# A change to a kernel

A Trainium2 kernel in raw Bass. Each change is traced through the code before it is run; then its result is given, and at the end why.

## The inputs

From the reference program:

~~~python
kernel_name = 'mk_adaln_d2_jaxref_r8_fe24c0'
~~~

The reference program's inputs, by name, type and shape:

~~~text
L0_attn_x: float32 [4, 1024, 128]
L0_attn_W_attn: float32 [128, 384]
L0_attn_b_attn: float32 [384]
L0_attn_W_proj: float32 [128, 128]
L0_attn_b_proj: float32 [128]
L0_ffn_gate_w: float32 [8, 128]
L0_ffn_experts_gate_up: float32 [8, 352, 128]
L0_ffn_experts_down: float32 [8, 128, 176]
L0_ffn_shared_gate_w: float32 [352, 128]
L0_ffn_shared_up_w: float32 [352, 128]
L0_ffn_shared_down_w: float32 [128, 352]
L0_ffn_shared_expert_gate_w: float32 [1, 128]
L0_c: float32 [4, 128]
L0_wmod: float32 [128, 768]
L1_attn_in_W: float32 [128, 128]
L1_attn_in_b: float32 [128]
L1_attn_log_dt: float32 [128]
L1_attn_C: float32 [128, 32, 2]
L1_attn_log_A_real: float32 [128, 32]
L1_attn_A_imag: float32 [128, 32]
L1_attn_D_skip: float32 [128]
L1_attn_glu_W: float32 [256, 128]
L1_attn_glu_b: float32 [256]
L1_attn_out_W: float32 [128, 128]
L1_attn_out_b: float32 [128]
L1_ffn_Wg: float32 [8, 128]
L1_ffn_W1: float32 [8, 352, 128]
L1_ffn_W2: float32 [8, 352, 128]
L1_ffn_W3: float32 [8, 128, 352]
L1_c: float32 [4, 128]
L1_wmod: float32 [128, 768]
~~~

## The kernel

This version passes the check below. Parts that the changes do not touch are left out, as marked.

~~~python
from contextlib import ExitStack
import numpy as np
import concourse.bass as bass
from concourse import mybir
F32 = mybir.dt.float32
BF16 = mybir.dt.bfloat16
U32 = mybir.dt.uint32
ALU = mybir.AluOpType
ACT = mybir.ActivationFunctionType
AX = mybir.AxisListType
P = 128
NB, T, C = 4, 1024, 128
TOK = NB * T
NT = TOK // P
TPB = T // P
ST = 512
NH, HD = 16, 8
HQ = 4
# ... lines 19 to 21 left out
KR = TERMS * HD
# ... lines 23 to 35 left out
def after(eng, sem, n):
    if not (isinstance(n, int) and n <= 0):
        eng.wait_ge(sem, n)
# ... lines 39 to 50 left out
    def __init__(self, eng, sem, base=0):
        self.eng, self.sem, self.base, self.n = eng, sem, base, 0
# ... lines 53 to 60 left out
        ins = v.bn_stats(st[:, u, :], x[:, u, :])
# ... lines 62 to 72 left out
        ins = v.bn_stats(st[:, t, :], w.x[:, t, :])
# ... lines 74 to 83 left out
        sb = lambda n, s, t=F32: ctx.enter_context(nc.sbuf_tensor(n, s, t))
        ps = lambda n, s, t=F32: ctx.enter_context(nc.psum_tensor(n, s, t))
        sem = lambda n: semaphore_of(nc, ctx, n)
# ... lines 87 to 130 left out
            def _(pool):
                pool.memset(w.empty[:], 0.0).then_inc(zero_set, 1)
                pool.memset(spare[:], 0.0).then_inc(zero_set, 1)
                pool.wait_ge(zero_set, 2)
                for k, rows in enumerate((w.empty, spare)):
                    pool.iota(rows[:, :, C:C + 1].bitcast(U32), pattern=[[P, NE], [0, 1]], base=2 * TOK + k * NE * P,
                              channel_multiplier=1).then_inc(zero_set, 1)
            @block.scalar
            def _(act):
                act.wait_ge(c_in, 64)
                nc.scalar.activation(csS[:], csT[:], ACT.Silu).then_inc(silu_done, 1)
                act.wait_ge(st_step, 8)
                nc.scalar.activation(w.t1[:], w.t1[:], ACT.Sqrt).then_inc(root_done, 1)
                s4_exponentials(act)
# ... lines 145 to 193 left out
            def _(pe):
                pe.wait_ge(silu_done, 1)
                for l in range(2):
                    for j in range(6):
                        ins = nc.tensor.matmul(mps[:, l, j, :], wm[:, l, j * C:(j + 1) * C], csS[:, l, :], start=True, stop=True)
                ins.then_inc(cols_ps, 1)
                pe.wait_ge(cols_done, 1)
                for rnd, comps in enumerate(((2, 5), (3, 4), (0, 1))):
                    pe.wait_ge(gate_out, rnd)
                    for l in range(2):
                        for a, j in enumerate(comps):
                            for b in range(NB):
                                ins = nc.tensor.matmul(gps[:, 2 * l + a, b, :], csB[:, l * NB + b, :], wm[:, l, j * C:(j + 1) * C],
                                                       start=True, stop=True)
                    ins.then_inc(gate_ps, 1)
                pe.wait_ge(perm_done, 1)
                for a in range(2):
                    ins = nc.tensor.transpose(pb[:, 2 * a:2 * a + 2], bperm[:, a, :], w.ident[0:2, 0:2])
                ins.then_inc(bias_ps, 1)
                s4_transposes(pe)
def qkv_phase(nc, w, d):
    with ExitStack() as ctx:
        sb = lambda n, s, t=F32: ctx.enter_context(nc.sbuf_tensor(n, s, t))
        ps = lambda n, s, t=F32: ctx.enter_context(nc.psum_tensor(n, s, t))
        sem = lambda n: semaphore_of(nc, ctx, n)
# ... lines 219 to 231 left out
        NS = 2 * NB
        with nc.Block() as block:
# ... lines 234 to 290 left out
            def _(pe):
                def project(b, u):
                    s = 2 * b + u
                    pe.wait_ge(h_done, s + 1)
                    for n in range(4):
                        after(pe, qk_out, 4 * (s - 1) + n + 1)
                        nc.tensor.matmul(pq[:, n, :], w.wqk[:, n, :], hT[u][:], start=True, stop=True).then_inc(qk_ps, 1)
                    after(pe, v_out, s - 1)
                    for j in range(4):
                        ins = nc.tensor.matmul(pv[:, u, j * C:(j + 1) * C], hT[u][:, j * C:(j + 1) * C],
                                               w.wqkv[:, 2 * C:3 * C], start=True, stop=True)
                    ins.then_inc(v_ps, 1)
                def transpose(b, u):
                    s = 2 * b + u
                    pe.wait_ge(norm_done, s + 1)
                    after(pe, h_done, s - 1)
                    for j in range(4):
                        ins = nc.tensor.transpose(pT[:, u, j * C:(j + 1) * C], xn[u][:, j, :], w.ident[:])
                    ins.then_inc(tr_done, 1)
                staged(pe, NS, (1, project), (0, transpose))
            @block.sync
            def _(sp):
                def store(b, u):
                    s = 2 * b + u
                    for n, ready in enumerate((hi_done, mid_done, lo_done)):
                        sp.wait_ge(ready, s + 1)
                        dst = d.qk[:, :, n].rearrange("s b c t -> b c s t")[bass.ds(b, 1), :, :, u * ST:(u + 1) * ST][0]
                        sp.dma_start(dst, term[u][n][:]).then_inc(stored[u], 16)
                for b in range(4):
                    for s in range(2):
                        src = bass.AP(d.onesb.tensor, d.onesb.offset, [[PAIR, 2], [1, PAIR]])
                        sp.dma_start(w.qk[b][64 * s + KR:64 * s + KR + 2, 1].rearrange("p x t -> p (x t)"), src).then_inc(w.ones_in, 16)
                def first_loads(b, u):
                    if b == 1 and u == 0:
                        for half in range(2):
                            sp.wait_ge(stored[half], 16 * 3)
                    if b > 0 and 2 * b + u < 6:
                        load_quad(sp, w, d, 2 * b + u - 2)
                staged(sp, NS, (0, store), (0, first_loads))
                for u in range(2):
                    sp.wait_ge(stored[u], NB * 16 * 3)
# ... lines 332 to 342 left out
OPENING = [0, 3]
# ... lines 344 to 346 left out
PBUF = [0, 1, 2, 3, 0, 1, 2, 0, 1, 3]
# ... lines 348 to 355 left out
NTI = len(TITEMS)
LAST = [max(m for m, units in enumerate(TITEMS) if any(c == cc for cc, u in units)) for c in range(NCH)]
# ... lines 358 to 362 left out
NS = len(SITEMS)
# ... lines 364 to 367 left out
def _ring():
    before = [("s", 0, n) for n in range(NS)] + [("s", 1, 0), ("s", 1, 1), (MAXT, 0, 0), ("s", 1, 2)]
    out = {(t, m): [] for t in range(NQUAD + 1) for m in range(NTI)}
    for t in range(1, NQUAD):
        for n in range(3 if t == 1 else 0, NS):
            at = place_of(t, n)
            out[at // NTI, at % NTI].append(("s", t, n))
        at = place_of(t, NS - 1) + 3
# ... lines 376 to 387 left out
PAIR = 2 * T
def load_quad(sp, w, d, t):
    b, quad, buf = t // NQ, t % NQ, w.qk[t % 4]
    row = 0
    for n, rows in enumerate((3, 2, 1)):
        for side, term, step in ((0, n, 0), (1, 0, C * T)):
            for s in range(2):
                at = b * (3 * C * T) + quad * (HD * HQ * T) + (side * NB * 3 + term) * (C * T) + s * PAIR
                src = bass.AP(d.qk.tensor, at, [[step, rows], [HQ * T, HD], [1, PAIR]])
                lo = 64 * s + row * HD
                sp.dma_start(buf[lo:lo + rows * HD, side].rearrange("p x t -> p (x t)"), src).then_inc(w.qk_in[t % 4], 16)
        row += rows
def attention_phase(nc, w, d):
    with ExitStack() as ctx:
        sb = lambda n, s, t=F32: ctx.enter_context(nc.sbuf_tensor(n, s, t))
        ps = lambda n, s, t=F32: ctx.enter_context(nc.psum_tensor(n, s, t))
        sem = lambda n: semaphore_of(nc, ctx, n)
# ... lines 405 to 438 left out
        with nc.Block() as block:
# ... lines 440 to 473 left out
            def _(sp):
                def max_to_rows(t):
                    sp.wait_ge(s_free, MAX_AT[t])
                    for s in range(2):
                        for r in range(2):
                            at = 64 * s + KR + r
                            sp.dma_start(qk[t % 4][at:at + 1, 0].rearrange("o x (k q) -> o (x k) q", k=TPB),
                                         mrow[t % 2][16 * s:16 * s + 16, r, :]).then_inc(m_in[t % 4], 16)
                max_to_rows(0)
                for t in range(NQUAD):
                    if t + 1 < NQUAD:
                        max_to_rows(t + 1)
                    if t + 4 < NQUAD:
                        sp.wait_ge(t_ready, NTI * (t + 1))
                        load_quad(sp, w, d, t + 4)
            @block.tensor
            def _(pe):
# ... lines 491 to 497 left out
                def s_item(t, n):
# ... lines 499 to 503 left out
                    for at, x in enumerate(heads):
                        for s in range(2):
                            lo = 64 * s
                            ins = nc.tensor.matmul(out[:, s, at * wd:(at + 1) * wd], qk[t % 4][lo:lo + KR, 0, x, i * P:(i + 1) * P],
                                                   qk[t % 4][lo:lo + KR, 1, x, c0:c0 + wd], start=True, stop=not diag,
                                                   skip_group_check=True, tile_position=(lo, 0))
                        for u in range(2 * diag):
                            for s in range(2):
                                lo = 64 * s
                                ins = nc.tensor.matmul(out[:, s, (at + 1) * wd - P + 64 * u:(at + 1) * wd], w.half[lo:lo + 64, 0, u, :],
                                                       w.half[lo:lo + 64, 1, u, 64 * u:], start=False, stop=u == 1,
                                                       skip_group_check=True, tile_position=(lo, 0))
# ... lines 516 to 534 left out
                def scores(t, m):
# ... lines 536 to 539 left out
                    for bank, (c, u) in enumerate(TITEMS[m]):
                        s, x = UNITS[u]
                        lo = 64 * s
                        for j, q0, n, col in CHUNKS[c][1]:
                            ins = nc.tensor.matmul(slot_of(t, m)[:, bank, col:col + n], qk[t % 4][lo:lo + KR + 2, 1, x, j * P:(j + 1) * P],
                                                   qk[t % 4][lo:lo + KR + 2, 0, x, q0:q0 + n], start=True, stop=True,
                                                   skip_group_check=True, tile_position=(lo, 0))
# ... lines 547 to 565 left out
                def after_item(t, m):
                    for c in range(NCH):
                        at = NTI * t + m - LAST[c] - (4 if c in OPENING else 3)
# ... lines 569 to 581 left out
            def _(act):
                def o_copy(t, half):
                    act.wait_ge(pv_done, NCH * t + HALF_END[half] + 1)
                    nc.scalar.copy(osb[half][:], ops[:]).then_inc(o_out, 1)
                for t in range(NQUAD):
                    for m, units in enumerate(TITEMS):
                        c, u = units[0]
                        n = WIDTH[c]
                        for cc, uu in units:
                            if uu == 0:
                                after(act, pv_done, pv_before(t, cc))
                        act.wait_ge(t_ready, NTI * t + m + 1)
                        at = PBUF[c] * HQ + u
                        nc.scalar.activation(prob[:, at:at + len(units), 0:n], slot_of(t, m)[:, :, 0:n], ACT.Exp,
                                             scale=float(HD) ** -0.5).then_inc(exp_done, 1)
                        if m == 3 and t > 0:
                            o_copy(t - 1, 1)
                        if m == 11:
                            o_copy(t, 0)
                o_copy(NQUAD - 1, 1)
            @block.vector
            def _(dve):
# ... lines 604 to 610 left out
                def s_item(t, n):
                    i, c0, wd, heads = SITEMS[n]
                    src = ready()[:, :, 0:len(heads) * wd].rearrange("p s (x k) -> p s x k", k=wd)
# ... lines 614 to 620 left out
                def max_item(t):
                    src = ready()[0:HQ * TPB, 0, 0:P]
                    nc.vector.tensor_copy(mrow[t % 2][:, 0, :], src).then_inc(max_hi, 1)
                    dve.wait_ge(max_hi, t + 1)
                    freed(nc.vector.tensor_tensor(mrow[t % 2][:, 1, :], src, mrow[t % 2][:, 0, :], ALU.subtract))
                def o_item(t, half):
                    src = ready()[:, 0].rearrange("p (x h e) -> p x h e", x=4, h=HQ)
                    nc.vector.reciprocal(rec[half][:], src[:, :, :, HD]).then_inc(rec_done, 1)
                    dve.wait_ge(rec_done, 2 * t + half + 1)
                    dst = w.y[:, t, half * 4:half * 4 + 4, :]
# ... lines 631 to 646 left out
        sb = lambda n, s, t=F32: ctx.enter_context(nc.sbuf_tensor(n, s, t))
        ps = lambda n, s, t=F32: ctx.enter_context(nc.psum_tensor(n, s, t))
        sem = lambda n: semaphore_of(nc, ctx, n)
# ... lines 650 to 657 left out
            def _(act):
                def rows(b, u):
                    after(act, y_tr, 2 * b + u - 1)
                    yb = w.y[:].rearrange("p (b q) k c -> p b k q c", q=NQ)[:, bass.ds(b, 1), u * 4:u * 4 + 4, :, :]
                    for j in range(4):
                        ins = nc.scalar.copy(ys[u][:, j, :].rearrange("p (q c) -> p q c", q=NQ), yb[:, 0, j])
                    ins.then_inc(y_in, 1)
                staged(act, 2 * NB, (0, rows))
            @block.tensor
            def _(pe):
                def transpose(b, u):
                    s = 2 * b + u
                    pe.wait_ge(y_in, s + 1)
                    after(pe, y_T, s - 1)
                    for j in range(4):
                        ins = nc.tensor.transpose(pT[:, u, j * C:(j + 1) * C], ys[u][:, j, :], w.ident[:])
                    ins.then_inc(y_tr, 1)
                def project(b, u):
                    s = 2 * b + u
                    pe.wait_ge(y_T, s + 1)
                    after(pe, x_done, s - 1)
                    for j in range(4):
                        ins = nc.tensor.matmul(po[:, u, j * C:(j + 1) * C], yT[u][:, j * C:(j + 1) * C], w.wo[:], start=True, stop=True)
                    ins.then_inc(o_ps, 1)
                staged(pe, 2 * NB, (0, transpose), (1, project))
            @block.vector
            def _(dve):
                def transposed(b, u):
                    s = 2 * b + u
                    dve.wait_ge(y_tr, s + 1)
                    after(dve, o_ps, s - 1)
                    nc.vector.tensor_copy(yT[u][:], pT[:, u, :]).then_inc(y_T, 1)
                def residual(b, u):
                    s = 2 * b + u
                    dve.wait_ge(o_ps, s + 1)
                    link = Chain(dve, o_step, s)
                    g4 = w.gate[:, 0, bass.ds(b, 1), :].to_broadcast([P, 4, C])
                    link(nc.vector.tensor_tensor(o[u][:], po[:, u, :].rearrange("p (j c) -> p j c", j=4), g4, ALU.mult))
                    xs = w.x[:, bass.ds(b * TPB + u * 4, 4), :]
                    nc.vector.tensor_tensor(xs, xs, o[u][:], ALU.add).then_inc(x_done, 1)
                staged(dve, 2 * NB, (0, transposed), (1, residual))
NE = 8
SI = 352
# ... lines 701 to 703 left out
LAG = 2
RTILES = NT + 1
EMPTY = NE * RTILES
XROWS = (EMPTY + NE) * P
# ... lines 708 to 710 left out
def weights_parts(nc, w, d, layer, ctx, banks_of, freed):
    I = (176, 352)[layer]
# ... lines 713 to 715 left out
    sb = lambda n, s, t=F32: ctx.enter_context(nc.sbuf_tensor(f"{n}_w{layer}", s, t))
    sem = lambda n: semaphore_of(nc, ctx, f"{n}_w{layer}")
# ... lines 718 to 725 left out
    def load(sp, e):
# ... lines 727 to 737 left out
        else:
            for k, src in enumerate(srcs):
                sp.dma_start(rows[u][:, k], src.rearrange("(n p) c -> p n c", p=R)).then_inc(w_in[u], 16)
        sp.dma_start(dn[u][:, 0:dn_src.shape[1]], dn_src).then_inc(w_in[u], 16)
    def transposes(pe, e):
# ... lines 743 to 745 left out
        up, bank = banks_of(e)
# ... lines 747 to 758 left out
    def copies(act, e):
        nk, width = (2, SI) if e == NE else (NK, I)
        act.wait_ge(w_tr, place(e) + 1)
        up, bank = banks_of(e)
# ... lines 763 to 765 left out
        dst, cs = w.shd if e == NE else w.down[:, e], chunks_of(width)
        full = [m for m, cw in enumerate(cs) if cw == cs[0]]
        ins = nc.scalar.copy(dst[0:cs[0], 0:len(full), :], bank[0:cs[0], 0:len(full) * C].rearrange("p (m c) -> p m c", c=C))
# ... lines 769 to 776 left out
def route_parts(nc, w, d, layer, ctx, bank):
    NR = NE + 1 if layer == 0 else NE
    cols = chunks_of(SI)
# ... lines 780 to 783 left out
    sb = lambda n, s, t=F32: ctx.enter_context(nc.sbuf_tensor(f"{n}_{layer}", s, t))
    sem = lambda n: semaphore_of(nc, ctx, f"{n}_{layer}")
# ... lines 786 to 850 left out
    def sync_part(sp):
# ... lines 852 to 859 left out
        for e in range(NE):
            at = sp.value_load(w.tail[0:1, e:e + 1], min_val=0, max_val=XROWS - P)
            sp.dma_start(d.xg[layer][bass.ds(at, P), :], w.empty[:, e]).then_inc(tails_out, 16)
# ... lines 863 to 877 left out
    def vector_part(dve):
        link = Chain(dve, r_step)
# ... lines 880 to 883 left out
        def rows(b):
            dve.wait_ge(root_done, b + 1)
            link(v.reciprocal(w.rstd[:, tiles_of(b)], w.t1[:, tiles_of(b)]))
            for u in range(2):
# ... lines 888 to 894 left out
                v.tensor_tensor(h, h, w.modr[:, 2 * layer, b:b + 1, :].to_broadcast([P, 4, C]), ALU.add).then_inc(h_done, 1)
        def experts_of(b):
# ... lines 897 to 903 left out
            if layer == 0:
                v.tensor_tensor(ex[:, s, :], top[:, s, :], top[:, s, 0:1].to_broadcast([P, TPB, 8]), ALU.subtract).then_inc(sub_done, 1)
# ... lines 906 to 921 left out
        def places(b):
# ... lines 923 to 934 left out
            v.tensor_tensor(row[:], rank_ps.rearrange("p (e t) -> p e t", e=NE),
                            first_row[:].rearrange("p (e o) -> p e o", o=1).to_broadcast([P, NE, TPB]), ALU.add).then_inc(ranked, 1)
# ... lines 937 to 1002 left out
    def scalar_part(act):
# ... lines 1004 to 1006 left out
        def transposed(s):
            act.wait_ge(tr_done, s + 1)
            after(act, lg_ps, s - HB + 1)
            nc.scalar.copy(hT[:, s % HB, :], pT).then_inc(hT_done, 1)
        def second_copy(b):
            act.wait_ge(h_done, 2 * b + 2)
            nc.scalar.copy(w.h[1][:, tiles_of(b), 0:C], w.h[0][:, tiles_of(b), 0:C]).then_inc(h_kept, 1)
# ... lines 1014 to 1059 left out
    def tensor_part(pe):
# ... lines 1061 to 1067 left out
        def logits(s):
# ... lines 1069 to 1071 left out
            for j in range(4):
                at = (4 * u + j) * NR
# ... lines 1074 to 1136 left out
def experts_parts(nc, w, d, layer, ctx, bank, routed):
    cols = chunks_of((176, 352)[layer])
    M = len(cols)
    WST = 3
    sb = lambda n, s, t=F32: ctx.enter_context(nc.sbuf_tensor(f"{n}_{layer}", s, t))
    sem = lambda n: semaphore_of(nc, ctx, f"{n}_{layer}")
# ... lines 1143 to 1161 left out
    def expert_reader(eng):
        words = {}
        def expert(n):
            at = n + LAG
# ... lines 1166 to 1169 left out
    def sync_part(sp):
        sp.wait_ge(routed.tables_set, 2)
        for k in range(2):
            sp.wait_ge(w.scattered[layer][k], 16 * NT)
        rows = d.xg[layer].rearrange("(i p) c -> i p c", p=P)
        for n in range(NSLOT):
            after(sp, y_done, n - UN + 1)
            at = sp.value_load(w.tile_row[0:1, n:n + 1], min_val=0, max_val=EMPTY + NE - 1)
            sp.dma_start(xt[n % UN][:], rows[bass.ds(at, 1)][0]).then_inc(x_in[n % UN], 16)
# ... lines 1179 to 1184 left out
    def scalar_part(act):
        expert = expert_reader(act)
        def x_copy(n):
            act.wait_ge(in_ps, n + 1)
            after(act, up_ps, n - 3)
            nc.scalar.copy(xT[n % 4][:], pT[n % 2]).then_inc(in_T, 1)
        def lay_up(n):
            after(act, up_ps, n - WST + 1)
            e = expert(n)
            nc.scalar.copy(up_at[n % WST][:, M * P:M * P + 352], w.up[:, bass.ds(e, 1)][:, 0, 1, :]).then_inc(up_laid, 1)
# ... lines 1195 to 1217 left out
    def vector_part(dve):
# ... lines 1219 to 1236 left out
        def gated(b):
            of_batch = w.sh[:, b * TPB:(b + 1) * TPB, :]
            nc.vector.tensor_tensor(of_batch, of_batch, w.gate[:, 1, b:b + 1, :].to_broadcast([P, TPB, C]), ALU.mult).then_inc(sh_gated, 1)
# ... lines 1240 to 1304 left out
def combine_parts(nc, w, d, layer, ctx):
    sb = lambda n, s, t=F32: ctx.enter_context(nc.sbuf_tensor(f"{n}_{layer}", s, t))
    sem = lambda n: semaphore_of(nc, ctx, f"{n}_{layer}")
# ... lines 1308 to 1311 left out
    def sync_part(sp):
        for u in range(UN):
            sp.wait_ge(w.y_out[layer][u], 16 * (NSLOT // UN))
        for s in range(2 * NB):
            u = s % 4
            after(sp, x_done, s - 3)
            for k in range(2):
                at = k * TOK + s * ST
                sp.dma_start(gat[k][u], d.yk[at:at + ST, :].rearrange("(j p) c -> p j c", p=P)).then_inc(got[u], 16)
    def vector_part(dve):
        v = nc.vector
        link = Chain(dve, c_step)
# ... lines 1324 to 1351 left out
def layer_phase(nc, w, d, layer):
    with ExitStack() as ctx:
        bank = ctx.enter_context(nc.psum_tensor(f"banks_{layer}", [P, 8, ST], F32))
# ... lines 1355 to 1359 left out
            def _(sp):
                routed.sync(sp)
                experts.sync(sp)
                combined.sync(sp)
            @block.gpsimd
            def _(pool):
                routed.gpsimd(pool)
                experts.gpsimd(pool)
            @block.vector
            def _(dve):
                routed.vector(dve)
                experts.vector(dve)
                combined.vector(dve)
            @block.scalar
            def _(act):
                routed.scalar(act)
                experts.scalar(act)
                combined.scalar(act)
            @block.tensor
            def _(pe):
                routed.tensor(pe)
                experts.tensor(pe)
NSTATE = 32
R_, PH_, CR_, CI_, DR_, DI_ = range(6)
CG = P // NSTATE
NG = C // CG
LW = P + 1
GI = 4
# ... lines 1388 to 1390 left out
    m.u_all = w.v[:].rearrange("p a b c -> p (a b c)").rearrange("p (c t) -> p c t", t=NT)
# ... lines 1392 to 1394 left out
def s4_coefficient_parts(nc, d, m, ctx):
    glub, inb, outb, dskip = m.glub, m.inb, m.outb, m.dskip
    sb = lambda n, s, t=F32: ctx.enter_context(nc.sbuf_tensor(n, s, t))
    ps = lambda n, s, t=F32: ctx.enter_context(nc.psum_tensor(n, s, t))
    sem = lambda n: semaphore_of(nc, ctx, n)
# ... lines 1400 to 1417 left out
    def loads(sp):
        srcs = [d.in_W, d.glu_W[0:C], d.glu_W[C:2 * C], d.out_W]
        for k, src in enumerate(srcs):
            sp.dma_start(wsrc[:, k, :], src).then_inc(s_in, 16)
# ... lines 1422 to 1425 left out
        with nc.allow_non_contiguous_dma(reason="vectors as columns"):
            sp.dma_start(ldt[:], col(d.log_dt)).then_inc(s_in, 16)
            for g in range(GI):
                sp.dma_start(dskip[g * NSTATE:g * NSTATE + CG, :],
                             d.D_skip.rearrange("(n g c) -> g c n", g=GI, c=CG)[g]).then_inc(s_in, 16)
            for k in range(2):
                sp.dma_start(glub[:, k:k + 1], col(d.glu_b[k * C:(k + 1) * C])).then_inc(s_in, 16)
        sp.dma_start(inb[:], d.in_b.rearrange("(o c) -> o c", o=1).to_broadcast([P, C])).then_inc(s_in, 16)
        sp.dma_start(outb[:], d.out_b.rearrange("(o c) -> o c", o=1).to_broadcast([P, C])).then_inc(s_in, 16)
        sp.wait_ge(z_done, 1)
        sp.dma_start(d.coef.rearrange("a (h n) -> h a n", n=NSTATE), co[:]).then_inc(co_out, 16)
# ... lines 1437 to 1456 left out
    def coefficients(dve):
        v = nc.vector
        link = Chain(dve, c_step)
# ... lines 1460 to 1484 left out
        cmul(co[:, CR_, :], co[:, CI_, :], cc[:, :, 0], cc[:, :, 1], zz[:, 1, :], zz[:, 0, :])
        v.tensor_scalar(zz[:, 2, :], ea[:], -1.0, None, ALU.mult)
        link(v.tensor_scalar(zz[:, 3, :], raw[:, 1, :], -1.0, None, ALU.mult))
        cmul(zz[:, 0, :], zz[:, 1, :], co[:, CR_, :], co[:, CI_, :], zz[:, 2, :], zz[:, 3, :])
        link(v.tensor_scalar(den[:], den[:], 2.0, None, ALU.mult))
        v.tensor_tensor(co[:, CR_, :], zz[:, 0, :], den[:], ALU.mult)
        v.tensor_tensor(co[:, CI_, :], zz[:, 1, :], den[:], ALU.mult).then_inc(z_done, 1)
    def results(dve):
# ... lines 1493 to 1498 left out
        v.tensor_copy(m.cols[:], pc[:].rearrange("p (a g) -> p a g", a=6))
    return loads, transposes, exponentials, coefficients, results
def s4_core(nc, w, d, m):
    cols, dskip, inT, inb, u_all, h = m.cols, m.dskip, m.inT, m.inb, m.u_all, m.h_keep
    NI = NG // GI
    CI = GI * CG
    with ExitStack() as ctx:
        sb = lambda n, s, t=F32: ctx.enter_context(nc.sbuf_tensor(n, s, t))
        sem = lambda n: semaphore_of(nc, ctx, n)
        powr = sb("powr", [P, 2, NG, LW])
        arena = sb("arena", [P, 2, NG * LW])
        vr = sb("vr", [P, NI, 2, GI, P])
# ... lines 1511 to 1517 stand in the diff
        matrix = lambda x, at: x[:, at:at + CI * P].rearrange("p (c l) -> p c l", l=P)
        flat, vflat = arena[:].rearrange("p a x -> p (a x)"), vr[:].rearrange("p n a g l -> p (n a g l)")
        low = [matrix(flat, u * CI * P) for u in range(4)]
# ... lines 1521 to 1538 stand in the diff
        by_l = w.iota[:, 0:LW].rearrange("p (o l) -> p o l", o=1).to_broadcast([P, NG, LW])
        by_g = lambda a: cols[:, a, :].rearrange("p (g o) -> p g o", o=1).to_broadcast([P, NG, LW])
        with nc.Block() as block:
            @block.sync
            def _(sp):
                def matrix_in(n):
                    src = bass.AP(d.kpad.tensor, n * (CI * 2 * P) + 1, [[1, P], [2 * P, CI], [1, P]])
                    sp.dma_start(tz[n], src).then_inc(tz_in[n], 16)
                sp.wait_ge(k_done, 1)
                sp.dma_start(d.kpad[:, 0:P], zk[:]).then_inc(k_stored, 16)
                for g in range(GI):
                    sp.dma_start(d.kpad.rearrange("(n g c) l -> g c n l", g=GI, c=CG)[g, :, :, P:2 * P],
                                 k_all[g * NSTATE:g * NSTATE + CG, :, :]).then_inc(k_stored, 16)
                sp.wait_ge(k_stored, 16 * (1 + GI))
# ... lines 1553 to 1555 left out
                sp.wait_ge(s_ps, NI)
# ... lines 1557 to 1561 left out
                for n in range(NI):
                    sp.wait_ge(y_out, n + 1)
                    dst = bass.AP(d.yt.tensor, n * (CI * TOK), [[P, P], [CG * TOK, GI], [1, P]])
                    sp.dma_start(dst, yl[n % 2]).then_inc(y_st[n % 2], 16)
                for u in range(2):
                    sp.wait_ge(y_st[u], 16 * (NI // 2))
            @block.vector
            def _(dve):
                v = nc.vector
                link = Chain(dve, i_step)
                def rows(s):
                    b, t0 = s // 2, 4 * s
                    for t in range(t0, t0 + 4):
                        ins = v.tensor_scalar(h[:, t, :], w.x[:, t, :], w.mean[:, t:t + 1], w.rstd[:, t:t + 1], ALU.subtract, ALU.mult)
                    link(ins)
                    hs = h[:, t0:t0 + 4, :]
                    link(v.tensor_tensor(hs, hs, w.moda[:, 1, b:b + 1, :].to_broadcast([P, 4, C]), ALU.mult))
# ... lines 1579 to 1591 stand in the diff
                step(v.tensor_tensor(powr[:, 1], by_l, by_g(PH_), ALU.mult))
                step(v.tensor_scalar(rnd, powr[:, 1], ROUND, ROUND, ALU.add, ALU.subtract))
                v.tensor_tensor(powr[:, 1], powr[:, 1], rnd, ALU.subtract).then_inc(phase_done, 1)
                step(v.memset(cdiag[:], 0.0))
                for c in range(CG):
                    r = slice(c * NSTATE, (c + 1) * NSTATE)
                    v.tensor_copy(cdiag[r, :, 0, c], cols[r, CR_, :])
                    ins = v.tensor_scalar(cdiag[r, :, 1, c], cols[r, CI_, :], -1.0, None, ALU.mult)
                ins.then_inc(diag_done, 1)
                for s in range(3):
                    rows(s)
                dve.wait_ge(size_done, 1)
                for a in range(2):
                    dve.wait_ge(sin_done, a + 1)
                    v.tensor_tensor(powr[:, 1 - a], powr[:, 1 - a], mag, ALU.mult).then_inc(powers_done, 1)
                for s in range(3, 2 * NB):
                    rows(s)
                dve.wait_ge(k_out, NI)
                for g in range(GI):
                    r = slice(g * NSTATE, g * NSTATE + CG)
                    v.tensor_tensor(k_all[r, :, 0], k_all[r, :, 0], dskip[r, :], ALU.add)
                v.memset(zk[:], 0.0).then_inc(k_done, 1)
                for n in range(NI):
                    states_out(n)
                dve.wait_ge(s_out, NI)
                link = Chain(dve, r_step)
                dve.wait_ge(k_stored, 16 * (1 + GI))
                link(v.memset(h_all[:, 0], 0.0))
                for t in range(1, TPB):
                    hp = h_all[:, t - 1].rearrange("p g a b -> p g (a b)")
                    for k, a in enumerate((DR_, DI_)):
                        cb = cols[:, a, :].rearrange("p (g o) -> p g o", o=1).to_broadcast([P, NG, 2 * NB])
                        ins = v.tensor_tensor(q[:, k].rearrange("p g a b -> p g (a b)"), hp, cb, ALU.mult)
                    link(ins)
# ... lines 1626 to 1642 stand in the diff
                    hb = h[:, b * TPB:(b + 1) * TPB, :]
# ... lines 1644 to 1655 stand in the diff
                    act.wait_ge(tr_done, s + 1)
                    after(act, u_ps, s - 1)
                    nc.scalar.copy(hT[s % 2], bank[:, s % 2, :]).then_inc(hT_done, 1)
                def inputs_out(s):
                    act.wait_ge(u_ps, s + 1)
                    dst = u_all.rearrange("p c t -> p t c")[:, 4 * s:4 * s + 4, :]
                    nc.scalar.copy(dst, bank[:, 2 + s % 2, :].rearrange("p (j c) -> p j c", j=4)).then_inc(u_out, 1)
                def powers_out(n):
                    act.wait_ge(v_ps, n + 1)
                    for a in range(2):
                        ins = nc.scalar.copy(vr[:, n, a], bank[:, 4 + a, :].rearrange("p (g l) -> p g l", g=GI))
                    ins.then_inc(v_out, 1)
# ... lines 1668 to 1679 stand in the diff
                    nc.scalar.activation(yl[n % 2], bank[:, (4 + n) % 8, :].rearrange("p (g l) -> p g l", g=GI), ACT.Gelu).then_inc(y_out, 1)
                for g in range(NG):
                    ins = nc.scalar.activation(mag[:, g, :], w.iota[:, 0:LW], ACT.Exp, scale=cols[:, R_, g:g + 1])
                ins.then_inc(size_done, 1)
                act.wait_ge(phase_done, 1)
                nc.scalar.activation(powr[:, 0], powr[:, 1], ACT.Abs).then_inc(phase_done, 1)
                act.wait_ge(phase_done, 2)
                nc.scalar.activation(powr[:, 1], powr[:, 1], ACT.Sin, scale=TWO_PI).then_inc(sin_done, 1)
                nc.scalar.activation(powr[:, 0], powr[:, 0], ACT.Sin, scale=-TWO_PI, bias=half_pi[:]).then_inc(sin_done, 1)
                transposed(0)
# ... lines 1690 to 1693 left out
                inputs_out(2)
                powers_out(0)
                for i in range(3):
                    powers_out(2 * i + 1)
                    transposed(3 + i)
                    powers_out(2 * i + 2)
                    inputs_out(3 + i)
                powers_out(7)
                for i in range(2):
                    transposed(6 + i)
# ... lines 1704 to 1717 stand in the diff
                    pe.wait_ge(h_done, s + 1)
                    after(pe, hT_done, s - 1)
                    for j in range(4):
                        ins = nc.tensor.matmul(bank[:, s % 2, j * C:(j + 1) * C], h[:, 4 * s + j, :], w.flip[:], start=True, stop=True)
                    ins.then_inc(tr_done, 1)
                def project(s):
                    pe.wait_ge(hT_done, s + 1)
                    after(pe, u_out, s - 1)
                    out = bank[:, 2 + s % 2, :]
                    nc.tensor.matmul(out, ones[:], inb[0:1, :].rearrange("p (o c) -> p o c", o=1).to_broadcast([1, 4, C]), start=True, stop=False,
                                     skip_group_check=True)
                    for j in range(4):
                        ins = nc.tensor.matmul(out[:, j * C:(j + 1) * C], hT[s % 2][:, j * C:(j + 1) * C], inT[:], start=False, stop=True,
                                               skip_group_check=True)
                    ins.then_inc(u_ps, 1)
                def powers(n):
                    pe.wait_ge(powers_done, 2)
                    after(pe, v_out, n)
                    for a in range(2):
                        for g in range(GI):
                            ins = nc.tensor.transpose(bank[:, 4 + a, g * P:(g + 1) * P], powr[:, a, n * GI + g, 0:P], w.ident[:])
                    ins.then_inc(v_ps, 1)
                def kernel(n):
                    pe.wait_ge(diag_done, 1)
                    after(pe, k_out, n - 1)
                    for a in range(2):
                        for g in range(GI):
                            ins = nc.tensor.matmul(bank[g * NSTATE:(g + 1) * NSTATE, 6 + n % 2, 0:P], cdiag[:, n * GI + g, a, :],
                                                   powr[:, a, n * GI + g, 0:P], start=a == 0, stop=a == 1, skip_group_check=True,
                                                   tile_position=(0, g * NSTATE))
# ... lines 1748 to 1759 stand in the diff
                    for g in range(GI):
                        for c in range(CG):
                            ins = nc.tensor.matmul(bank[c * NT:(c + 1) * NT, (4 + n) % 8, g * P:(g + 1) * P], u_all[:, n * CI + g * CG + c, :],
                                                   tz[n][:, g * CG + c, :], start=g == 0, stop=False, skip_group_check=True,
# ... lines 1764 to 1774 stand in the diff
                project(0)
                transpose(2)
                project(1)
                project(2)
                powers(0)
                for i in range(3):
                    powers(2 * i + 1)
                    transpose(3 + i)
                    powers(2 * i + 2)
                    project(3 + i)
# ... lines 1785 to 1791 left out
                for n in range(NI):
                    states(n)
                pe.wait_ge(k_out, NI)
                for n in range(4):
                    local_part(n)
                pe.wait_ge(s_out, NI)
                for n in range(4, NI):
# ... lines 1799 to 1804 left out
        sb = lambda n, s, t=F32: ctx.enter_context(nc.sbuf_tensor(n, s, t))
        ps = lambda n, s, t=F32: ctx.enter_context(nc.psum_tensor(n, s, t))
        sem = lambda n: semaphore_of(nc, ctx, n)
# ... lines 1808 to 1817 left out
            def _(sp):
                def load(b, u):
                    s = 2 * b + u
                    after(sp, z_ps, s - 1)
                    sp.dma_start(yT[u][:], d.yt[:, bass.ds(s * ST, ST)]).then_inc(y_in[u], 16)
                staged(sp, 2 * NB, (0, load))
            @block.tensor
            def _(pe):
                def gates(b, u):
                    s = 2 * b + u
                    pe.wait_ge(y_in[u], 16 * b + 16)
                    after(pe, y2_done, s - 1)
                    for k in range(2):
                        ins = nc.tensor.matmul(pz[:, 2 * u + k, :], gluT[:, k, :], yT[u][:], start=True, stop=True)
                    ins.then_inc(z_ps, 1)
                def project(b, u):
                    s = 2 * b + u
                    pe.wait_ge(y2_done, s + 1)
                    after(pe, o_step, s)
                    for j in range(4):
                        ins = nc.tensor.matmul(po[:, u, j * C:(j + 1) * C], y2[u][:, j * C:(j + 1) * C], outT[:], start=True, stop=True)
                    ins.then_inc(o_ps, 1)
                staged(pe, 2 * NB, (0, gates), (1, project))
            @block.scalar
            def _(act):
                def sigmoid(b, u):
                    s = 2 * b + u
                    act.wait_ge(z_ps, s + 1)
                    after(act, y2_done, s - 1)
                    nc.scalar.activation(sig[u][:], pz[:, 2 * u + 1, :], ACT.Sigmoid, bias=glub[:, 1:2]).then_inc(sg_done, 1)
                staged(act, 2 * NB, (0, sigmoid))
            @block.vector
            def _(dve):
                v = nc.vector
                def gated(b, u):
                    s = 2 * b + u
                    dve.wait_ge(sg_done, s + 1)
                    after(dve, o_ps, s - 1)
                    v.scalar_tensor_tensor(out=y2[u][:], in0=pz[:, 2 * u, :], scalar=glub[:, 0:1], in1=sig[u][:],
                                           op0=ALU.add, op1=ALU.mult).then_inc(y2_done, 1)
                def residual(b, u):
                    s = 2 * b + u
                    dve.wait_ge(o_ps, s + 1)
                    link = Chain(dve, o_step, s)
                    link(v.tensor_tensor(o[u][:], po[:, u, :].rearrange("p (j c) -> p j c", j=4),
                                         w.gate[:, 2, bass.ds(b, 1), :].to_broadcast([P, 4, C]), ALU.mult))
                    xs = w.x[:, bass.ds(b * TPB + u * 4, 4), :]
                    v.tensor_tensor(xs, xs, o[u][:], ALU.add).then_inc(x_done, 1)
                staged(dve, 2 * NB, (0, gated), (1, residual))
def program(nc, d):
    d.qk = nc.dram_tensor("qk", [2, NB, 3, C, T], BF16, kind="Internal").ap()
# ... lines 1869 to 1871 left out
    d.yt = nc.dram_tensor("yt", [C, TOK], F32, kind="Internal").ap()
    d.kpad = nc.dram_tensor("kpad", [C, 2 * P], F32, kind="Internal").ap()
    w = Work()
    with ExitStack() as ctx:
        sb = lambda n, shape, t=F32: ctx.enter_context(nc.sbuf_tensor(n, shape, t))
# ... lines 1877 to 1898 left out
        m.cols = sb("cols", [P, 6, NG])
        operands = ExitStack()
        w.qk = [operands.enter_context(nc.sbuf_tensor(f"qk{b}", [P, 2, 2, T], BF16)) for b in range(4)]
# ... lines 1902 to 1939 left out
def _constants():
    bf16 = mybir.dt.np(BF16)
    at = np.arange(P)
# ... lines 1943 to 1973 left out
~~~

## The check

Each version is built for the chip and then run in the instruction-level simulator with its race detector on. The run must end, and the outputs must be finite and agree with the reference within bounds. A version can fail by a data race, a semaphore race, a deadlock, NaN or inf, wrong values, a read of memory that it has not written, or a refusal by the build. The simulator fills memory that was never written with NaN and refuses most reads of bytes that still belong to an earlier tile.

## Change 1, to the kernel above

~~~diff
--- before.py
+++ after.py
@@ -1511,7 +1511,7 @@
         cdiag = sb("cdiag", [P, NG, 2, NSTATE])
         s_all, h_all = sb("s_all", [P, TPB, NG, 2, NB]), sb("h_all", [P, TPB, NG, 2, NB])
         q = sb("hq", [P, 2, NG, 2, NB])
-        zk = sb("zk", [P, P])
+        zk, y_odd = sb("zk", [P, P]), sb("y_odd", [P, ST])
         half_pi, ones = sb("half_pi", [P, 1]), sb("ones_row", [1, P])
         bank = ctx.enter_context(nc.psum_tensor("s4_banks", [P, 8, ST], F32))
         rnd, mag = (arena[:, k].rearrange("p (g l) -> p g l", l=LW) for k in range(2))
@@ -1521,18 +1521,17 @@
         tz = low + [matrix(vflat, (2 + u) * CI * P) for u in range(2)] + low[0:2]
         qc = vflat[:, 0:4 * NG * NT].rearrange("p (k g t) -> p k g t", k=4, g=NG)
         h_c = cdiag
-        hflat, sflat = h_all[:].rearrange("p t g a b -> p (t g a b)"), s_all[:].rearrange("p t g a b -> p (t g a b)")
+        hflat = h_all[:].rearrange("p t g a b -> p (t g a b)")
         hT = [hflat[:, u * ST:(u + 1) * ST] for u in range(2)]
         k_all = hflat[:, 2 * ST:4 * ST].rearrange("p (n l) -> p n l", l=P)
-        yl = [hflat[:, u * ST:(u + 1) * ST].rearrange("p (g l) -> p g l", g=GI) for u in range(2)]
-        hd = [sflat[:, u * 2 * ST:(u + 1) * 2 * ST].rearrange("p (g a c t) -> p g a c t", g=GI, a=2, c=CG) for u in range(2)]
+        yl = [x.rearrange("p (g l) -> p g l", g=GI) for x in (q[:].rearrange("p k g a b -> p (k g a b)"), y_odd[:])]
         p_step, i_step, r_step, o_step = sem("p_step"), sem("i_step"), sem("r_step4"), sem("o_step4")
         phase_done, size_done, sin_done, powers_done, diag_done = (sem("phase_done"), sem("size_done"), sem("ssin_done"),
                                                                   sem("powers_done"), sem("diag_done"))
         h_done, tr_done, hT_done, u_ps, u_out = (sem("sh_done"), sem("str_done"), sem("shT_done"), sem("u_ps"), sem("u_out"))
         v_ps, v_out, k_ps, k_out, k_done, k_stored = (sem("v_ps4"), sem("v_out4"), sem("k_ps"), sem("k_out"), sem("k_done"),
                                                      sem("k_stored"))
-        scanned, s_ps, s_out, hc_done, z_set, hd_done = sem("scanned"), sem("s_ps4"), sem("s_out4"), sem("hc_done"), sem("z_set"), sem("hd_done")
+        s_ps, s_out, hc_done = sem("s_ps4"), sem("s_out4"), sem("hc_done")
         tz_in = [sem(f"tz_in{n}") for n in range(NI)]
         t_ps, y_ps, y_out = sem("t_ps"), sem("y_ps"), sem("y_out4")
         y_st = [sem(f"y_st{u}") for u in range(2)]
@@ -1579,13 +1578,9 @@
                     v.tensor_tensor(hs, hs, w.moda[:, 0, b:b + 1, :].to_broadcast([P, 4, C]), ALU.add).then_inc(h_done, 1)
                 def states_out(n):
                     dve.wait_ge(s_ps, n + 1)
-                    for c in range(CG):
-                        r = slice(c * NSTATE, (c + 1) * NSTATE)
-                        src = bank[r, 2 * (n % 2):2 * (n % 2) + 2, :].rearrange("p a (g c b t) -> p a g c b t", g=GI, c=CG, b=NB)
-                        for a in range(2):
-                            dst = s_all[r, :, n * GI:(n + 1) * GI, a, :].rearrange("p t g b -> p g b t")
-                            ins = v.tensor_copy(dst, src[:, a, :, c])
-                    ins.then_inc(s_out, 1)
+                    src = bank[:, n % 4, 0:2 * GI * NT].rearrange("p (x t) -> p x t", t=TPB)
+                    dst = s_all[:, :, n * GI:(n + 1) * GI].rearrange("p t g a b -> p (g a b) t")
+                    v.tensor_copy(dst, src).then_inc(s_out, 1)
                 step = Chain(dve, p_step)
                 v.memset(ones[:], 1.0)
                 v.memset(half_pi[:], np.pi / 2)
@@ -1626,17 +1621,19 @@
                     link(v.tensor_tensor(q[:, 0], q[:, 0], s_all[:, t - 1], ALU.add))
                     v.tensor_tensor(h_all[:, t, :, 0, :], q[:, 0, :, 0, :], q[:, 1, :, 1, :], ALU.subtract)
                     link(v.tensor_tensor(h_all[:, t, :, 1, :], q[:, 0, :, 1, :], q[:, 1, :, 0, :], ALU.add))
-                dve.sem_inc(scanned, 1)
-                hr, hi = (h_all[:, :, :, a, :].rearrange("p t g b -> p g b t") for a in range(2))
-                cb = lambda a: cols[:, a, :].rearrange("p (g o u) -> p g o u", o=1, u=1).to_broadcast([P, NG, NB, TPB])
-                by_tile = lambda x: x.rearrange("p g (b t) -> p g b t", b=NB)
-                v.tensor_tensor(by_tile(qc[:, 0]), hr, cb(CR_), ALU.mult)
-                v.tensor_tensor(by_tile(qc[:, 1]), hi, cb(CI_), ALU.mult)
-                v.tensor_tensor(by_tile(qc[:, 2]), hr, cb(CI_), ALU.mult)
-                link(v.tensor_tensor(by_tile(qc[:, 3]), hi, cb(CR_), ALU.mult))
-                v.tensor_tensor(h_c[:, :, 0, :], qc[:, 0], qc[:, 1], ALU.subtract)
-                v.scalar_tensor_tensor(out=h_c[:, :, 1, :], in0=qc[:, 2], scalar=-1.0, in1=qc[:, 3], op0=ALU.mult,
-                                       op1=ALU.subtract).then_inc(hc_done, 1)
+                PIECE = NG // 4
+                for k in range(4):
+                    gs = slice(k * PIECE, (k + 1) * PIECE)
+                    hr, hi = (h_all[:, :, gs, a, :].rearrange("p t g b -> p g b t") for a in range(2))
+                    cb = lambda a: cols[:, a, gs].rearrange("p (g o u) -> p g o u", o=1, u=1).to_broadcast([P, PIECE, NB, TPB])
+                    by_tile = lambda x: x.rearrange("p g (b t) -> p g b t", b=NB)
+                    v.tensor_tensor(by_tile(qc[:, 0, gs]), hr, cb(CR_), ALU.mult)
+                    v.tensor_tensor(by_tile(qc[:, 1, gs]), hi, cb(CI_), ALU.mult)
+                    v.tensor_tensor(by_tile(qc[:, 2, gs]), hr, cb(CI_), ALU.mult)
+                    link(v.tensor_tensor(by_tile(qc[:, 3, gs]), hi, cb(CR_), ALU.mult))
+                    v.tensor_tensor(h_c[:, gs, 0, :], qc[:, 0, gs], qc[:, 1, gs], ALU.subtract)
+                    v.scalar_tensor_tensor(out=h_c[:, gs, 1, :], in0=qc[:, 2, gs], scalar=-1.0, in1=qc[:, 3, gs], op0=ALU.mult,
+                                           op1=ALU.subtract).then_inc(hc_done, 1)
                 link = Chain(dve, o_step)
                 link(v.tensor_tensor(h[:], h[:], m.outb[:].rearrange("p (o c) -> p o c", o=1).to_broadcast([P, NT, C]), ALU.add))
                 for b in range(NB):
@@ -1644,12 +1641,6 @@
                     ins = v.tensor_tensor(hb, hb, w.gate[:, 2, b:b + 1, :].to_broadcast([P, TPB, C]), ALU.mult)
                 link(ins)
                 v.tensor_tensor(w.x[:], w.x[:], h[:], ALU.add)
-            @block.gpsimd
-            def _(pool):
-                pool.wait_ge(scanned, 1)
-                for u in range(2):
-                    ins = pool.memset(hd[u], 0.0)
-                ins.then_inc(z_set, 1)
             @block.scalar
             def _(act):
                 def transposed(s):
@@ -1668,12 +1659,6 @@
                 def kernel_out(n):
                     act.wait_ge(k_ps, n + 1)
                     nc.scalar.copy(k_all[:, n, :], bank[:, 6 + n % 2, 0:P]).then_inc(k_out, 1)
-                def states_in(n):
-                    after(act, y_ps, n - 1)
-                    for c in range(CG):
-                        r = slice(c * NSTATE, (c + 1) * NSTATE)
-                        ins = nc.scalar.copy(hd[n % 2][r, :, :, c, :], h_c[r, n * GI:(n + 1) * GI, :, :])
-                    ins.then_inc(hd_done, 1)
                 def gelu(n):
                     act.wait_ge(y_ps, n + 1)
                     after(act, y_st[n % 2], 16 * (n // 2))
@@ -1704,14 +1689,8 @@
                     for n in range(4 * i, 4 * i + 4):
                         kernel_out(n)
                     inputs_out(6 + i)
-                act.wait_ge(z_set, 1)
-                act.wait_ge(hc_done, 1)
-                states_in(0)
-                states_in(1)
                 for n in range(NI):
                     gelu(n)
-                    if n + 2 < NI:
-                        states_in(n + 2)
             @block.tensor
             def _(pe):
                 def transpose(s):
@@ -1748,12 +1727,14 @@
                     ins.then_inc(k_ps, 1)
                 def states(n):
                     pe.wait_ge(v_out, n + 1)
-                    after(pe, s_out, n - 1)
-                    for a in range(2):
-                        for g in range(GI):
-                            ins = nc.tensor.matmul(bank[:, 2 * (n % 2) + a, g * P:(g + 1) * P], vr[:, n, a, g, :],
-                                                   u_all[:, (n * GI + g) * CG:(n * GI + g + 1) * CG, :].rearrange("p c t -> p (c t)"),
-                                                   start=True, stop=True)
+                    after(pe, s_out, n - 3)
+                    for g in range(GI):
+                        for a in range(2):
+                            at = (2 * g + a) * NT
+                            for c in range(CG):
+                                r = slice(c * NSTATE, (c + 1) * NSTATE)
+                                ins = nc.tensor.matmul(bank[r, n % 4, at:at + NT], vr[:, n, a, g, r], u_all[:, (n * GI + g) * CG + c, :],
+                                                       start=True, stop=True, skip_group_check=True, tile_position=(0, c * NSTATE))
                     ins.then_inc(s_ps, 1)
                 def local_part(n):
                     pe.wait_ge(tz_in[n], 16)
@@ -1764,11 +1745,14 @@
                                                    tile_position=(0, c * NT))
                     ins.then_inc(t_ps, 1)
                 def state_part(n):
-                    pe.wait_ge(hd_done, n + 1)
+                    pe.wait_ge(hc_done, n // 2 + 1)
                     for g in range(GI):
                         for a in range(2):
-                            ins = nc.tensor.matmul(bank[:, (4 + n) % 8, g * P:(g + 1) * P], hd[n % 2][:, g, a].rearrange("p c t -> p (c t)"),
-                                                   powr[:, a, n * GI + g, 1:LW], start=False, stop=a == 1, skip_group_check=True)
+                            for c in range(CG):
+                                r = slice(c * NSTATE, (c + 1) * NSTATE)
+                                ins = nc.tensor.matmul(bank[r, (4 + n) % 8, g * P:(g + 1) * P], h_c[r, n * GI + g, a, :],
+                                                       powr[r, a, n * GI + g, 1:LW], start=False, stop=a == 1, skip_group_check=True,
+                                                       tile_position=(c * NSTATE, c * NSTATE))
                     ins.then_inc(y_ps, 1)
                 transpose(0)
                 transpose(1)
~~~

### Trace

1. Hunks in order.
 - Allocation: `y_odd` [P, ST] fp32 is added, 2048 bytes per partition.
 - Views and semaphores: `sflat` and `hd` go. `yl` moves from `hflat` to `q` and `y_odd`. `scanned`, `z_set` and `hd_done` go.
 - `states_out`: eight quadrant copies become one copy from bank `n % 4`.
 - Scan tail: one pass over 32 groups becomes four pieces of 8, each with one `hc_done` increment.
 - The gpsimd block that zeroed `hd` goes.
 - `states_in`, its definition and its calls with their waits go.
 - `states`: 8 full matmuls become 32 column-tiled ones, with `after(pe, s_out, n - 3)`.
 - `state_part`: reads `h_c` directly in 32x32 diagonal tiles and waits on `hc_done`.

2. Constants: NG = 32, GI = 4, NI = 8, CG = 4, NT = 32, TPB = 8, NB = 4, CI = 16, ST = 512. `q` holds 2*32*2*4 = 512 floats per partition, so its flat form splits into [P, 4, 128] exactly. `y_odd` gives the same shape. The DMA destination `[[P, P], [CG * TOK, GI], [1, P]]` has matching counts.

3. Space. The printed lines give `powr` and `arena` 33024 bytes each, `vr` 32768, and `cdiag`, `s_all` and `h_all` 8192 each. The persistent buffers are mostly in left-out lines, so the total cannot be formed. Growth is 2 KiB; this stays a small open risk.

4. `states` operands. For n=0, g=0, a=0, c=3: out is `bank[96:128, 0, 0:32]`, lhsT is `vr[:, 0, 0, 0, 96:128]` (K=128, M=32), rhs is `u_all[:, 3, :]` (128 x 32). `tile_position=(0, 96)` matches the output's start partition 96 and the operands' start 0. `kernel` has the same geometry. The old product had all four channels' columns for every row, and the copy kept only rows of c against columns of c. The new matmul computes just that block, so values agree. The last offset is (2*3+1)*32 = 224, ending at 256, the 256 of `2 * GI * NT`.

5. Does `start=True` damage a neighbour's result? It clears bits over the bank and quadrant, not data, and no matmul in `states` accumulates. Earlier columns keep their data. Closed by `start=True, stop=True` on every one.

6. Bank reuse. Trip n=0 to 3 uses banks 0 to 3 with no `s_out` wait (n - 3 <= 0). n=4 waits for `s_out >= 1`, which says bank 0 was copied; n=7 waits for 4, bank 3. Exact.
 Who last read banks 0 to 3 beforehand? `transposed` read 0 and 1, `inputs_out` read 2 and 3. The old `states(0)` and `states(1)` also covered those four banks without an `s_out` wait. Any wait for `u_out` must lie in lines 1785 to 1791, left out; those lines are unchanged and both versions read all 32 columns of `u_all` at n=0. The new order touches each bank no earlier than the old.

7. `states_out`. Source columns are (2g+a)*32 + token tile, and the token tile is b*8 + t. With t=8 split off, x = (2g+a)*4 + b. Destination strides are t 256, g 8, a 4, b 1, so `(g a b)` merges into 32 contiguous elements in the same order. Shapes are [128, 32, 8] on both sides. It is one PSUM input on VectorE with an fp32 SBUF output. Middle trip n=4: groups 16 to 19, bank 0, after `s_ps >= 5`. Closed.

8. Pieces. Piece k covers groups 8k to 8k+7. `hr` is [P, 8, 4, 8], `cb` broadcasts [P, 8, 1, 1] to it, and `by_tile(qc[:, 0, gs])` has that shape too. The `link` on the fourth product stands before the two combines that read `qc`. Pieces write disjoint `gs`, so no write meets an earlier piece's read. The lambdas are called within their own iteration, so late binding does no harm.
 `qc` is the first 4096 floats of `vflat`; `tz[4]` and `tz[5]` are 4096 to 8192. The earlier readers of `vr` have finished by `dve.wait_ge(s_out, NI)`. `h_c` is `cdiag`, whose kernel matmuls finished by `dve.wait_ge(k_out, NI)`.

9. Count of `hc_done`. `state_part(n)` reads groups 4n to 4n+3 and waits for n//2 + 1: n=0 and 1 want 1 (groups 0 to 7), n=5 wants 3 (groups 16 to 23), n=7 wants 4. Four increments come from one VectorE stream. The increment is on the combine for a=1; the a=0 combine precedes it in VectorE's strict FIFO, as with the former single increment. DVE writes to later groups are disjoint bytes from what PE reads.

10. `state_part` operands. Stationary `h_c[32c:32c+32, grp, a, :]` is 32 x 32; moving `powr[32c:32c+32, a, grp, 1:129]` is 32 x 128; output `bank[32c:32c+32, ...]`. Row tile 32c and column tile 32c match the start partitions; the Trainium skill's TensorE page allows 0/32/64/96 and composes row with column tiling. The former `hd` was block diagonal with zeros elsewhere, so dropping zero blocks keeps the sum.
 Accumulation: `local_part` issues `start=g == 0` for every c, clearing each quadrant once, and later g overwrite on clear bits. `state_part` with `start=False` adds on the set bits, 32 partitions at a time, a whole quadrant.

11. Do different row tiles collide in one bank? Tiles c=0 to 3 write one bank together. AWS's quoted sentence says different row tiles may not access the same bank at once, which would be a PSUM conflict. The PSUM page of the Trainium skill measures that error for one bank × quadrant. Here row tile c writes only quadrant c, so two different row tiles never share a quadrant; the a=0 and a=1 matmuls of one quadrant have the same row tile. This is the least comfortable spot, and it closes on the matching start partitions of `h_c[r, ...]` and `bank[r, ...]`.

12. `yl` on `q`. Could `gelu(0)` overwrite `q` while the scan reads it? `gelu(0)` waits for `y_ps >= 1`, which follows `state_part(0)`, which follows `hc_done >= 1`, raised after the `link` that ends t=7. Nothing reads `q` afterwards. Were `yl` still in `hflat`, the later pieces' reads of `h_all` would be overwritten; the move removes that. `gelu(2)` waits for `y_st[0] >= 16` before reusing `q`; `gelu(7)` waits for `y_st[1] >= 48`. `y_odd` is written by `gelu(1)` before its store.

13. Removed waits. `z_set`, `scanned` and `hd_done` lose both their increments and their printed waits. `y_ps` still rises once per n, and eight distinct banks need no reuse wait: (4+n)%8 is 4 to 7, then 0 to 3, the latter after `pe.wait_ge(s_out, NI)`. PE waits on DVE, ACT on PE and SP, and DVE waits on none of the gelus, so no cycle forms.

14. No printed line yields a fault. The riskiest new access is the four row tiles sharing one bank, closed by the one-to-one pairing of row tile and quadrant; the `q` alias is closed by the `hc_done` to `y_ps` chain. What remains is the unseen SBUF total and the strictness of the bank rule. The forecast is a pass.

Verdict before the run: it passes the check (chance of passing: 84 in 100).

### Result

The version passed the check. It also gave the right result on a Trainium2 chip.

## Why change 1 passed

A near version failed with a data race:

~~~text
RaceCondition: Single-core race (core 0)
WRITE(h_all) without proper synchronization with prior op READ(h_all) which is DVE instruction #1453, but this WRITE is only synchronized with DVE instructions through #1450.
Prior Instruction I-15698 : DVE TensorTensor out=[dt.float32@vr_set+2304:[[8192, 128], [1, 256]]] in=[dt.float32@h_all_set+64:[[2048, 128], [8, 8], [1, 4], [256, 8]], dt.float32@cols_set+104:[[192, 128], [1, 8], [0, 4], [0, 8]]] op=AluOpType.mult 
Current Instruction I-15843 : ACT Activation wait:S[y_ps]>=1 out=[dt.float32@h_all_set:[[2048, 128], [1, 512]]] in=[dt.float32@s4_banks_set+2048:[[4096, 128], [1, 512]], 0, 1, 0] func=ActivationFunctionType.Gelu  update:S[y_out4]++1
~~~

From that version to this one:

~~~diff
--- before.py
+++ after.py
@@ -1512,5 +1512,5 @@
         s_all, h_all = sb("s_all", [P, TPB, NG, 2, NB]), sb("h_all", [P, TPB, NG, 2, NB])
         q = sb("hq", [P, 2, NG, 2, NB])
-        zk = sb("zk", [P, P])
+        zk, y_odd = sb("zk", [P, P]), sb("y_odd", [P, ST])
         half_pi, ones = sb("half_pi", [P, 1]), sb("ones_row", [1, P])
         bank = ctx.enter_context(nc.psum_tensor("s4_banks", [P, 8, ST], F32))
@@ -1525,5 +1525,5 @@
         hT = [hflat[:, u * ST:(u + 1) * ST] for u in range(2)]
         k_all = hflat[:, 2 * ST:4 * ST].rearrange("p (n l) -> p n l", l=P)
-        yl = [hflat[:, u * ST:(u + 1) * ST].rearrange("p (g l) -> p g l", g=GI) for u in range(2)]
+        yl = [x.rearrange("p (g l) -> p g l", g=GI) for x in (q[:].rearrange("p k g a b -> p (k g a b)"), y_odd[:])]
         p_step, i_step, r_step, o_step = sem("p_step"), sem("i_step"), sem("r_step4"), sem("o_step4")
         phase_done, size_done, sin_done, powers_done, diag_done = (sem("phase_done"), sem("size_done"), sem("ssin_done"),
~~~

The change lets `state_part(n)` start on `pe.wait_ge(hc_done, n // 2 + 1)`, so the first Gelu can run while VectorE still works on later pieces. The easiest break is therefore where that Gelu writes.

In the near version `yl` lay in `hflat`, the flat view of `h_all`. The message names a mult reading `h_all_set+64` and `cols_set+104`, with output at `vr_set+2304`. These offsets are group 8 of `hr`, `CI_` at group 8 (3*32+8) and `qc[:, 2, 8]` (2048+256): the third product of piece 1, DVE #1453. The Gelu's wait, `S[y_ps]>=1`, reaches back through `hc_done >= 1` only to #1450, the last instruction of piece 0. It writes the first 512 elements of `h_all`, the rows t = 0 and 1, whose groups 8 to 31 pieces 1 to 3 still read.

Here even trips write `q` and odd trips `y_odd`. Every scan read of `q` precedes piece 0's increment, because `link` closes each scan step. `y_odd` has no other user. Before the change one `hc_done` followed all four full-width products, so a Gelu into `h_all` was ordered after them.

The rule is the simulator's, stated in the message: one engine's write must be ordered after another engine's earlier reads of the same bytes. The row tiles sharing a bank are kept apart by the start partitions of `h_c[r, ...]` and `bank[r, ...]`, one quadrant each.

The trace in hindsight. The forecast was right. Step 12 decided it: the Gelu follows piece 0 through `hc_done` and `y_ps`, and it says that with `yl` in `hflat` "the later pieces' reads of `h_all` would be overwritten", which is the near version's message. 

Step 3 left the SBUF total open; the build settles it. Step 6 left the wait before the first `states` bank write to left-out lines; the simulator pass reports no race there. Step 14 called the row tiles sharing a bank the riskiest new access; the right result on the chip supports step 11's quadrant reading for this kernel.

To carry over. When one completion signal is split into per-piece signals, check each buffer that a consumer chain writes against the reads of the later pieces, since the first signal covers only the first piece.
